# A change to a kernel

A Trainium2 kernel in raw Bass. Each change is traced through the code before it is run; then its result is given, and at the end why.

## The inputs

From the reference program:

~~~python
kernel_name = 'mk_lm_tower_d1_tok_ids1024_r4_af2e3e'
~~~

The reference program's inputs, by name, type and shape:

~~~text
x: int32 [16, 256]
L0_tok_w: float32 [50257, 256]
L0_attn_cos: float32 [512, 128]
L0_attn_sin: float32 [512, 128]
L0_attn_Wq: float32 [256, 1024]
L0_attn_Wk: float32 [256, 3072]
L0_attn_Wv: float32 [256, 3072]
L0_attn_Wb: float32 [256, 24]
L0_attn_Wa: float32 [256, 8]
L0_attn_A_log: float32 [8]
L0_attn_dt_bias: float32 [8]
L0_attn_conv_q: float32 [1024, 4]
L0_attn_conv_k: float32 [3072, 4]
L0_attn_conv_v: float32 [3072, 4]
L0_attn_Wg: float32 [256, 1024]
L0_attn_rms_weight: float32 [128]
L0_attn_Wo: float32 [1024, 256]
L0_ffn_router_w: float32 [8, 256]
L0_ffn_w1: float32 [8, 256, 1024]
L0_ffn_b1: float32 [8, 1024]
L0_ffn_w2: float32 [8, 1024, 256]
L0_ffn_b2: float32 [8, 256]
~~~

## The kernel

This version passes the check below. Parts that the changes do not touch are left out, as marked.

~~~python
from contextlib import ExitStack
import concourse.bass as bass
from concourse import mybir
ALU = mybir.AluOpType
ACT = mybir.ActivationFunctionType
F32 = mybir.dt.float32
BF16 = mybir.dt.bfloat16
I32 = mybir.dt.int32
AX_X = mybir.AxisListType.X
P = 128
B, T, D = 16, 256, 256
N = B * T
H, HD, NH, CS = 8, 128, 3, 4
KD_ = D // P
E, F = 8, 1024
CAP = -(-3 * N // (2 * E))
C = 32
NC_ = T // C
R = NH * C
CB = B * C
IT = H * NC_
LEVELS = 5
TT = 2 * NH + 1
QT = NH
GATE = TT
G_MIN = -104.0
# ... lines 27 to 35 stand in the diff
          rms_weight, wo, router_w, w1, b1, w2, b2, out):
    with ExitStack() as ctx:
        def sem(name):
            return ctx.enter_context(nc.semaphore(name))
        h_dram = nc.dram_tensor("h_dram", [N, D], F32, kind="Internal").ap()
        o_dram = nc.dram_tensor("o_dram", [H, P, B, T], F32, kind="Internal").ap()
        xe_dram = nc.dram_tensor("xe_dram", [TRASH + N, D], F32, kind="Internal").ap()
        ye_dram = nc.dram_tensor("ye_dram", [TRASH, D], F32, kind="Internal").ap()
        ident = ctx.enter_context(nc.sbuf_tensor("ident", [P, P], F32))
        with ExitStack() as attn:
# ... lines 46 to 49 left out
            t["glog"] = sb("glog", [C, (IT + 1) * B])
            t["beta"] = sb("beta", [R, IT * B])
            t["neg_eg"] = sb("neg_eg", [R, IT * B])
            t["keep"] = sb("keep", [P, IT + 1])
            t["start"] = sb("start", [P, IT + 1])
            t["tri"] = sb("tri", [C, C])
            t["suf3"] = sb("suf3", [C, P])
            t["ones"] = sb("ones", [P, P])
# ... lines 58 to 70 left out
def embed(nc, t, ident, x, w_tok, wb, wa, a_log, dt_bias, h_dram, xe_dram, sem):
    QN = 4
    QT_ = NT // QN
    with ExitStack() as ctx:
# ... lines 75 to 97 left out
        pg = ctx.enter_context(nc.psum_tensor("pg", [P, 2, 512], F32))
# ... lines 99 to 141 left out
        def _(pool):
# ... lines 143 to 148 left out
            def step(ins):
                cnt[0] += 1
                ins.then_inc(s_cst, 1)
# ... lines 152 to 181 left out
        def _(dve):
            done = [0]
            def step(ins):
                done[0] += 1
                ins.then_inc(s_v, 1)
# ... lines 187 to 198 left out
            for q in range(QN):
# ... lines 200 to 205 left out
                dve.tensor_scalar(stat[:, 2, qs], stat[:, 0, qs], 0.0, None, ALU.mult).then_inc(s_cent, 1)
                dve.wait_ge(s_sq, q + 1)
                dve.tensor_reduce(stat[:, 1, qs], sq[:, :, :], AX_X, ALU.add).then_inc(s_var, 1)
                dve.wait_ge(s_sd, q + 1)
                step(dve.reciprocal(stat[:, 3, qs], stat[:, 2, qs]))
                dve.tensor_tensor(xn[:, qs, :], xn[:, qs, :],
                                  stat[:, 3, qs].unsqueeze(2).to_broadcast([P, QT_, D]),
                                  ALU.mult).then_inc(s_xn, 1)
# ... lines 214 to 216 left out
            beta = t["beta"].rearrange("p (h m) -> p h m", h=H)
# ... lines 218 to 227 left out
            dve.tensor_scalar(soft[:, 4, :], soft[:, 3, :], -1.0, None, ALU.add).then_inc(s_gv, 1)
# ... lines 229 to 241 left out
            step(dve.tensor_scalar(t["beta"][:, :], t["beta"][:, :], 0.5, 0.5, ALU.mult, ALU.add))
            step(dve.reciprocal(t["beta"][:, :], t["beta"][:, :]))
            dve.wait_ge(s_eg, 2)
            step(dve.tensor_scalar(t["neg_eg"][:, :], t["neg_eg"][:, :], -1.0, None, ALU.mult))
# ... lines 246 to 252 left out
        def _(act):
# ... lines 254 to 271 left out
            act.activation(expa[:, :], alog[:, :], ACT.Exp).then_inc(s_ga, 1)
            act.wait_ge(s_gv, 1)
            act.activation(soft[:, 2, :], soft[:, 1, :], ACT.Exp).then_inc(s_ga, 1)
            act.wait_ge(s_ga, 2)
            act.activation(soft[:, 1, :], soft[:, 2, :], ACT.Ln, bias=one32[:, :]).then_inc(s_ga, 1)
            act.activation(t["beta"][:, :], t["beta"][:, :], ACT.Exp, scale=-1.0).then_inc(s_ga, 1)
            for m in range(2):
                act.wait_ge(s_g, NC_ + m + 1)
                act.activation(t["neg_eg"][:, m * 512:(m + 1) * 512], pg[0:R, m, :],
                               ACT.Exp).then_inc(s_eg, 1)
        @block.tensor
        def _(pe):
# ... lines 284 to 297 left out
            for c in range(NC_):
                if c >= 2:
                    pe.wait_ge(s_gc, c - 1)
                for k in range(KD_):
                    mm = pe.matmul(pg[0:C, c % 2, :], wab[:, k, :], t["xnT"][:, k, c, :],
                                   start=(k == 0), stop=(k == KD_ - 1))
                mm.then_inc(s_g, 1)
# ... lines 305 to 310 left out
def attention(nc, t, ident, wq, wk, wv, wg, conv_q, conv_k, conv_v, o_dram, sem):
    with ExitStack() as ctx:
        def sb(name, shape, dt=F32):
            return ctx.enter_context(nc.sbuf_tensor(name, shape, dt))
        w_h = sb("w_h", [P, KD_, TT + 1, P])
        cw = sb("cw", [P, TT, CS])
        raw = sb("raw", [P, TT, B, C + CS - 1])
        cv = sb("cv", [P, TT, B, C])
        kq = sb("kq", [P, B, NH + 1, C])
        vq = sb("vq", [P, B, NH, C])
        ksq = sb("ksq", [P, B, NH, C])
        qsq = sb("qsq", [P, CB])
        gtri = sb("gtri", [C, B, C])
        ed = sb("ed", [P, B, C])
        sdn = sb("sdn", [P, B])
        dt_ = sb("dt_", [R, B, NH + 1, C])
        up = sb("up", [P, B, NH + 1, C])
        u0 = sb("u0", [R, B, R])
# ... lines 329 to 332 left out
        state = sb("state", [P, B, HD])
        vs = sb("vs", [R, B, HD])
        kd = sb("kd", [R, B, HD])
        xs = sb("xs", [P, B, HD])
        gate_n = sb("gate_n", [P, CB])
        gate = sb("gate", [P, CB])
        osq = sb("osq", [P, CB])
        rt = sb("rt", [P, CB])
        og = sb("og", [P, CB])
        sm = sb("sm", [R, 6, B])
        sdec = sb("sdec", [P, B])
        tok = sb("tok", [C, 2, B])
        tok2 = sb("tok2", [C, B // 2, C])
        ps = lambda name, shape: ctx.enter_context(nc.psum_tensor(name, shape, F32))
# ... lines 347 to 349 left out
        tb = ps("tb", [P, 2, 512])
        ta = ps("ta", [P, 2, 512])
        GW = [wa_, wb_]
        GT = [ta, tb]
        KKB = [wa_, wb_, tb[:, 0, :], tb[:, 1, :]]
# ... lines 355 to 366 stand in the diff
        NTOK = 4
        def lo_hi(ap3, lev, half):
            w = 1 << lev
            return ap3.rearrange("p b (m two w) -> p b m two w", two=2, w=w)[:, :, :, half, :]
        block = ctx.enter_context(nc.Block())
        @block.sync
        def _(sp):
            def load_head(h):
                for k in range(KD_):
                    rowsl = slice(k * P, (k + 1) * P)
                    for src, t0, n in ((wk, 0, NH), (wv, NH + 1, NH)):
                        v = src[rowsl, :].rearrange("p (i h c) -> p i h c", i=NH, h=H)
                        for i in range(NH):
                            sp.dma_start(w_h[:, k, t0 + i, :], v[:, i, bass.ds(h, 1), :].rearrange(
                                "p a c -> p (a c)")).then_inc(S["w"], 16)
                    for src, t0 in ((wq, QT), (wg, GATE)):
                        v = src[rowsl, :].rearrange("p (h c) -> p h c", h=H)
                        sp.dma_start(w_h[:, k, t0, :], v[:, bass.ds(h, 1), :].rearrange(
                            "p a c -> p (a c)")).then_inc(S["w"], 16)
                for src, t0, n in ((conv_k, 0, NH), (conv_q, QT, 1), (conv_v, NH + 1, NH)):
                    v = src.rearrange("(i h p) w -> p i h w", i=n, h=H)
# ... lines 388 to 397 stand in the diff
                    store(h, c, h * NC_ + c)
                load_head(h + 1)
                store(h, NC_ - 1, h * NC_ + NC_ - 1)
            with sp.Fori(0, NC_ - 1) as c:
# ... lines 402 to 408 stand in the diff
            def item(kind, a, base, k, it, chunk):
                bank = pj[:, k % 2, :]
                if not (it is None and k < 2):
                    pe.wait_ge(S["item_out"], base + k - 1)
# ... lines 413 to 420 stand in the diff
                        mm = pe.matmul(bank, w_h[:, h2, tile, :], chunk(h2),
                                       start=(h2 == 0), stop=(h2 == KD_ - 1))
                else:
                    src = kq if kind == "kn" else vq
                    for j in range(4):
# ... lines 426 to 431 stand in the diff
            with pe.Fori(0, IT) as it:
                base = it * NS + N0
                nxt = (it + 1) % NC_
                def chunk(h2):
                    return t["xnT"][:, h2, bass.ds(nxt, 1), :].rearrange("p a c -> p (a c)")
                todo = [(k, *s) for k, s in enumerate(STREAM)]
                def stream(n):
                    for _ in range(n):
                        k, kind, a = todo.pop(0)
                        if kind == "c" and a == 0:
                            pe.wait_ge(S["w"], wneed)
                        item(kind, a, base, k, it, chunk)
# ... lines 444 to 449 stand in the diff
                mm.then_inc(S["norm"], 1)
                pe.wait_ge(S["silu"], (it + 1) * TT)
# ... lines 452 to 466 stand in the diff
                                          yt[:, 8 * g + j, :], ident[0:R, 0:R])
                    mm.then_inc(S["z0t"], 1)
                stream(2)
                for lev in range(LEVELS):
                    last = lev == LEVELS - 1
                    for g in range(2):
# ... lines 473 to 476 left out
                        for j in range(8):
                            b = 8 * g + j
                            mm = pe.matmul(GW[g][0:R, j * R // 2:(j + 1) * R // 2], up[0:R, b, 0:NH, :],
                                           lo_hi(zt, lev, 0)[:, b], start=True, stop=True)
                        mm.then_inc(S["p2"], 1)
                    stream(N_AFTER[lev][0])
                    for g in range(2):
# ... lines 484 to 486 left out
                        for j in range(8):
# ... lines 488 to 492 left out
                            mm = pe.matmul(GW[g][0:R, j * R // 2:(j + 1) * R // 2], lhs, rhs,
                                           start=True, stop=True)
                        mm.then_inc(S["zn"], 1)
                    stream(N_AFTER[lev][1])
                    if not last:
                        for g in range(2):
                            pe.wait_ge(S["zadd"], 2 * LEVELS * it + 2 * lev + g + 1)
                            for j in range(8):
                                mm = pe.transpose(GT[g][0:R, j // 4, (j % 4) * P:(j % 4) * P + R],
                                                  zt[:, 8 * g + j, :], ident[0:R, 0:R])
                            mm.then_inc(S["ytt"], 1)
                assert not todo
                for g in range(4):
                    for j in range(4):
                        b = 4 * g + j
                        mm = pe.matmul(KSB[g][:, j * HD:(j + 1) * HD], kq[:, b, :, :],
                                       state[:, b, :], start=True, stop=True)
                    mm.then_inc(S["ks"], 1)
                for g in range(4):
# ... lines 512 to 518 left out
                    for j in range(4):
                        b = 4 * g + j
                        mm = pe.matmul(XB[g][0:R, j * HD:(j + 1) * HD], yt[:, b, :], vs[:, b, :],
                                       start=True, stop=True)
                    mm.then_inc(S["x"], 1)
                pe.wait_ge(S["qs"], 4 * (it + 1))
                pe.wait_ge(S["small"], NSM * (it + 1))
                for g in range(4):
                    pe.wait_ge(S["xo"], 4 * it + g + 1)
                    for j in range(4):
                        b = 4 * g + j
                        mm = pe.matmul(o_ps[:, b * C:(b + 1) * C], xs[:, b, :], up[:, b, NH, :],
                                       start=True, stop=True)
                mm.then_inc(S["o"], 1)
                for g in range(4):
                    for j in range(4):
                        b = 4 * g + j
                        mm = pe.matmul(SUB[g][:, j * HD:(j + 1) * HD], kd[:, b, :], xs[0:R, b, :],
                                       start=True, stop=True)
                    mm.then_inc(S["su"], 1)
                pe.wait_ge(S["oqs"], it + 1)
                pe.matmul(rms_ps, t["one_d"][:, :], osq[:, :], start=True, stop=True).then_inc(S["rms"], 1)
        @block.scalar
        def _(act):
            def item(kind, a, base, k, it):
                bank = pj[:, k % 2, :]
                nxt = 0 if it is None else it + 1
                act.wait_ge(S["item"], base + k + 1)
                if kind == "d":
                    if it is not None:
                        act.wait_ge(S["dt"], it + 1)
# ... lines 550 to 557 stand in the diff
                    act.copy(raw[:, a, :, CS - 1:], bank)
# ... lines 559 to 569 stand in the diff
                else:
                    for j in range(4):
                        b = 4 * a + j
                        ins = act.mul(vs[:, b, :], bank[0:R, j * HD:(j + 1) * HD], sm[:, 4, b:b + 1])
                ins.then_inc(S["item_out"], 1)
            def silu(tile, it):
                nxt = 0 if it is None else it + 1
# ... lines 577 to 582 stand in the diff
                silu(tile, None)
            with act.Fori(0, IT) as it:
                base = it * NS + N0
                todo = [(k, *s) for k, s in enumerate(STREAM)]
                def stream(n):
# ... lines 588 to 597 stand in the diff
                    act.wait_ge(S["z0t"], 2 * it + g + 1)
                    act.copy(zt[:, 8 * g:8 * g + 8, :],
                             GT[g][0:R, :, :].rearrange("p k (j r) -> p (k j) r", r=P)[:, :, 0:R]
                             ).then_inc(S["z0"], 1)
                stream(2)
                for lev in range(LEVELS):
                    stream(N_AFTER[lev][0])
                    stream(N_AFTER[lev][1])
# ... lines 606 to 619 left out
                act.wait_ge(S["qsq"], 2 * it + 1)
                for tile in range(NH):
                    silu(tile, it)
                act.wait_ge(S["o"], it + 1)
                act.activation(osq[:, :], o_ps, ACT.Square).then_inc(S["osq"], 1)
                for tile in range(NH, TT):
                    silu(tile, it)
                act.wait_ge(S["rms"], it + 1)
                act.activation(rt[:, :], rms_ps, ACT.Sqrt, bias=t["eps_rms"][:, :]).then_inc(S["rt"], 1)
        @block.vector
        def _(dve):
            def halo(keep, n):
                dve.tensor_scalar(raw[:, :, :, 0:CS - 1].rearrange("p t b w -> p (t b) w"),
                                  raw[:, :, :, C:].rearrange("p t b w -> p (t b) w"),
                                  keep, None, ALU.mult).then_inc(S["halo"], 1)
            def conv(tile, it):
                base = 0 if it is None else it * NS + N0
                k = (FIRST if it is None else STREAM).index(("c", tile))
                nxt = 0 if it is None else it + 1
                dve.wait_ge(S["item_out"], base + k + 1)
                for i in range(CS - 2, -1, -1):
                    n = nxt * NCV + (CS - 1) * tile + (CS - 2 - i)
                    if i < CS - 2:
                        dve.wait_ge(S["conv"], n)
# ... lines 644 to 674 stand in the diff
                    for j in range(4):
                        b = 4 * g + j
                        ins = dve.scalar_tensor_tensor(
                            out=up[0:R, b, :, :], in0=KKB[g][0:R, j * P:(j + 1) * P].rearrange(
# ... lines 679 to 684 stand in the diff
                    dve.wait_ge(S["u0"], 2 * it + g + 1)
                    dve.tensor_reduce(tok[:, 0, bs], u0[0:C, bs, C:2 * C], AX_X, ALU.add).then_inc(S["tok"], 1)
                    dve.tensor_reduce(tok[:, 1, bs], u0[C:2 * C, bs, 2 * C:], AX_X, ALU.add
                                      ).then_inc(S["tok"], 1)
                    dve.wait_ge(S["tok"], nt + 2)
                    dve.tensor_tensor(tok[:, 0, bs], tok[:, 0, bs], tok[:, 1, bs], ALU.mult
                                      ).then_inc(S["tok"], 1)
                    dve.wait_ge(S["tok"], nt + 3)
                    dve.tensor_tensor(tok2[:, :, :], tok[:, 0, bs].unsqueeze(2).to_broadcast([C, 8, C]),
                                      ident[0:C, 0:C].unsqueeze(1).to_broadcast([C, 8, C]), ALU.mult
                                      ).then_inc(S["tok"], 1)
                    dve.wait_ge(S["tok"], nt + 4)
                    dve.wait_ge(S["yi"], 2 * it + g + 1)
                    dve.tensor_tensor(yt[0:C, bs, 2 * C:], yt[0:C, bs, 2 * C:], tok2[:, :, :],
                                      ALU.add).then_inc(S["y0"], 1)
                conv(0, it)
                conv(1, it)
                for lev in range(LEVELS):
                    last = lev == LEVELS - 1
                    for g in range(2):
# ... lines 705 to 708 left out
                        if last:
                            w = C // 2
                            dve.tensor_tensor(
                                lo_hi(p2l, lev, 0)[:, 8 * g:8 * g + 8],
                                src.rearrange("p j (m w) -> p j m w", w=w),
                                mask.rearrange("p j (m w) -> p j m w", w=w), ALU.mult).then_inc(S["p2m"], 1)
                        else:
                            dve.tensor_tensor(p2[:, 8 * g:8 * g + 8, :], src, mask,
                                              ALU.mult).then_inc(S["p2m"], 1)
                    if lev == 0:
                        conv(2, it)
                    for g in range(2):
# ... lines 721 to 725 left out
                        dve.tensor_tensor(
                            dst, GW[g][0:R, 0:4 * R].rearrange("p (j m w) -> p j m w", j=8, w=w), dst,
                            ALU.add).then_inc(S["zadd"], 1)
                    if lev < 4:
                        conv(lev + 3, it)
# ... lines 731 to 743 stand in the diff
                        b = 4 * g + j
                        ins = dve.scalar_tensor_tensor(
# ... lines 746 to 755 stand in the diff
                g = t["glog"][:, 0:B] if it is None else t["glog"][:, bass.ds((it + 1) * B, B)]
                pool.tensor_tensor(gtri[:, :, :], g.unsqueeze(2).to_broadcast([C, B, C]),
                                   t["tri"][:, :].unsqueeze(1).to_broadcast([C, B, C]),
                                   ALU.mult).then_inc(S["gtri"], 1)
            def make_dt(base, it):
                k = (FIRST if it is None else STREAM).index(("d", 0))
                pool.wait_ge(S["item_out"], base + k + 1)
                if it is not None:
                    pool.wait_ge(S["up"], 4 * (it + 1))
# ... lines 765 to 787 stand in the diff
                    pool.wait_ge(S["up"], 4 * it + 2 * g + 2)
# ... lines 789 to 809 stand in the diff
    GT_ = G * P
    with ExitStack() as ctx:
        def sb(name, shape, dt=F32):
            return ctx.enter_context(nc.sbuf_tensor(name, shape, dt))
        wo_s = sb("wo_s", [P, H, D])
# ... lines 815 to 839 left out
        pr = [ctx.enter_context(nc.psum_tensor(f"pr{u}", [P, G, D], F32)) for u in range(2)]
        tp = ctx.enter_context(nc.psum_tensor("tp", [P, KD_, 512], F32))
        lp = ctx.enter_context(nc.psum_tensor("lp", [P, 512], F32))
        cp = ctx.enter_context(nc.psum_tensor("cp", [P, 512], F32))
# ... lines 844 to 846 left out
        s_c, s_ws, s_pr, s_hs, s_keep, s_v = (sem("c_" + n) for n in ("c", "ws", "pr", "hs", "keep", "v"))
# ... lines 848 to 860 left out
        def _(sp):
            sp.dma_start(wo_s[:, :, :], wo.rearrange("(h p) n -> p h n", h=H)).then_inc(s_w, 16)
            sp.dma_start(rw[:, :], rms_weight.unsqueeze(1)).then_inc(s_w, 16)
            def load(g, u):
                for hh in range(H):
                    src = o_dram[hh].rearrange("p (g b) t -> p g (b t)", b=GT_ // T)
                    sp.dma_start(o_in[:, u, hh, :], src[:, bass.ds(g, 1), :].rearrange(
                        "p a c -> p (a c)")).then_inc(s_in[u], 16)
                sp.dma_start(h_in[:, u, :, :], h_v[bass.ds(g, 1)].rearrange(
# ... lines 870 to 880 left out
        def _(pool):
            n = [0]
            def step(ins):
                n[0] += 1
                ins.then_inc(s_c, 1)
                pool.wait_ge(s_c, n[0])
            step(pool.memset(trif[:, :], 1.0))
            step(pool.affine_select(out=trif[:, :], in_=trif[:, :], compare_op=ALU.is_ge, fill=0.0, base=0,
                                    pattern=[[1, P]], channel_multiplier=-1))
            step(pool.iota(rank[:, :], [[-1, E]], base=E, channel_multiplier=0,
                           allow_small_or_imprecise_dtypes=True))
            step(pool.iota(ebase[:, :], [[CAP, E]], base=0, channel_multiplier=0,
# ... lines 893 to 895 left out
            def body(g, u, more):
                pool.wait_ge(s_hs, g + 3)
                pool.sem_inc(s_passed, 1)
                pool.tensor_copy(k["h2"][:, bass.ds(g * G, G), :], hs[:, :, :]).then_inc(s_keep, 1)
                pool.wait_ge(s_slot, g + 1)
                pool.sem_inc(s_passed, 1)
# ... lines 902 to 905 left out
                pool.sem_inc(s_sent, 1)
            groups(pool, body)
        @block.tensor
        def _(pe):
            def project(g, u):
                pe.wait_ge(s_in[u], GROUP_IN * (g // 2 + 1))
                pe.wait_ge(s_hs, g + 1)
                for j in range(G):
                    for hh in range(H):
                        mm = pe.matmul(pr[u][:, j, :], o_in[:, u, hh, j * P:(j + 1) * P], wo_s[:, hh, :],
                                       start=(hh == 0), stop=(hh == H - 1))
                mm.then_inc(s_pr, 1)
# ... lines 918 to 922 left out
            def body(g, u, more):
# ... lines 924 to 926 left out
                for kk in range(KD_):
                    for j in range(G):
                        mm = pe.transpose(tp[:, kk, j * P:(j + 1) * P], xc[:, u, j, kk * P:(kk + 1) * P],
                                          ident[:, :])
                mm.then_inc(s_tr, 1)
                pe.wait_ge(s_xt, g + 1)
                for j in range(G):
                    for kk in range(KD_):
                        mm = pe.matmul(lp[:, j * E:(j + 1) * E], xT[:, kk, j * P:(j + 1) * P], rt_w[:, kk, :],
                                       start=(kk == 0), stop=(kk == KD_ - 1))
                mm.then_inc(s_lg, 1)
# ... lines 938 to 942 left out
                for i in range(G):
                    mm = pe.matmul(cp[:, G * E:(G + 1) * E], onesb[:, :], ohb[:, i, :],
                                   start=(i == 0), stop=(i == G - 1))
                mm.then_inc(s_pos, 1)
            groups(pe, body)
        @block.scalar
        def _(act):
            act.wait_ge(s_w, 32)
            for hh in range(H):
                ins = act.mul(wo_s[:, hh, :], wo_s[:, hh, :], rw[:, 0:1])
            ins.then_inc(s_ws, 1)
            act.wait_ge(s_ws, 2)
            def body(g, u, more):
# ... lines 956 to 963 left out
                act.activation(ex[:, :, :], lg[:, :, :], ACT.Exp).then_inc(s_ex, 1)
            groups(act, body)
        @block.vector
        def _(dve):
            dve.sem_inc(s_hs, 2)
            dve.sem_inc(s_keep, 1)
            dve.sem_inc(s_sent, 2)
# ... lines 971 to 981 left out
            def body(g, u, more):
                m = [0]
                def step(ins):
                    m[0] += 1
                    ins.then_inc(s_v, 1)
# ... lines 987 to 990 left out
                dve.tensor_tensor(hs[:, :, :], pr[u][:, :, :], h_in[:, u, :, :], ALU.add).then_inc(s_hs, 1)
# ... lines 992 to 995 left out
                dve.tensor_tensor(xc[:, u, :, :], hs[:, :, :], bc(st[:, 0, :], D), ALU.add).then_inc(s_cen, 1)
                dve.wait_ge(s_sq, g + 1)
                dve.tensor_reduce(st[:, 1, :], sq[:, :, :], AX_X, ALU.add).then_inc(s_var, 1)
                dve.wait_ge(s_sd, g + 1)
                step(dve.reciprocal(st[:, 3, :], st[:, 2, :]))
                dve.tensor_tensor(xc[:, u, :, :], xc[:, u, :, :], bc(st[:, 3, :], D), ALU.mult).then_inc(s_xn, 1)
# ... lines 1002 to 1032 left out
                dve.tensor_tensor(slot[:, u, :], sc[:, 5, :], tr, ALU.add).then_inc(s_slot, 1)
                assert m[0] == NV, m[0]
            groups(dve, body)
def experts(nc, ident, w1, b1, w2, b2, xe_dram, ye_dram, sem):
    JT = CAP // P
    FT = F // P
    HALF = CAP // 2
    with ExitStack() as ctx:
# ... lines 1041 to 1051 left out
        tp = ctx.enter_context(nc.psum_tensor("d_tp", [P, 2, 512], F32))
        hp = ctx.enter_context(nc.psum_tensor("hp", [P, 4, 512], F32))
# ... lines 1054 to 1083 left out
        def _(pe):
            pe.wait_ge(s_one, 1)
            with pe.Fori(0, E // 2) as i:
                for u in range(2):
                    e = i * 2 + u
                    pe.wait_ge(s_in[u], i * NL + NL)
                    for q in range(NTR):
                        pe.wait_ge(s_xt, e * NTR + (q + 1))
                        for j4 in range(4):
                            kk, j = divmod(4 * q + j4, JT)
                            mm = pe.transpose(tp[:, q % 2, j4 * P:(j4 + 1) * P],
                                              xe[:, u, j, kk * P:(kk + 1) * P], ident[:, :])
                        mm.then_inc(s_tr, 1)
                    pe.wait_ge(s_xt, e * NTR + (NTR + 2))
                    for f in range(FT):
                        for half in range(2):
                            q = 2 * f + half
                            pe.wait_ge(s_g, e * NH2 + (q + 1))
                            for kk in range(KD_):
                                mm = pe.matmul(hp[:, q % 4, 0:HALF], w1s[:, u, kk, f * P:(f + 1) * P],
                                               xT[:, kk, half * HALF:(half + 1) * HALF],
                                               start=(kk == 0), stop=(kk == KD_ - 1))
                            mm.then_inc(s_h, 1)
# ... lines 1107 to 1115 left out
        def _(act):
            act.sem_inc(s_g, 4)
# ... lines 1118 to 1131 left out
        def _(dve):
            dve.memset(one[:, :], 1.0).then_inc(s_one, 1)
            dve.sem_inc(s_xt, 2)
            dve.sem_inc(s_ye, 2)
            for u in range(2):
                dve.sem_inc(s_out[u], 16)
# ... lines 1138 to 1148 left out
def combine(nc, k, ye_dram, out, sem):
    Q = 4
    QN = NT // Q
    with ExitStack() as ctx:
# ... lines 1153 to 1164 left out
        def _(dve):
            for q in range(Q):
                qs = slice(q * QN, (q + 1) * QN)
                dve.wait_ge(s_y[q], 16 * QN)
                dve.tensor_tensor(yr[:, qs, :], yr[:, qs, :],
                                  k["weight"][:, qs].unsqueeze(2).to_broadcast([P, QN, D]),
                                  ALU.mult).then_inc(s_m, 1)
                dve.wait_ge(s_m, q + 1)
                dve.tensor_tensor(yr[:, qs, :], yr[:, qs, :], k["h2"][:, qs, :], ALU.add).then_inc(s_a, 1)
# ... lines 1174 to 1198 left out
~~~

## The check

Each version is built for the chip and then run in the instruction-level simulator with its race detector on. The run must end, and the outputs must be finite and agree with the reference within bounds. A version can fail by a data race, a semaphore race, a deadlock, NaN or inf, wrong values, a read of memory that it has not written, or a refusal by the build. The simulator fills memory that was never written with NaN and refuses most reads of bytes that still belong to an earlier tile.

## Change 1, to the kernel above

~~~diff
--- before.py
+++ after.py
@@ -27,9 +27,9 @@
 LN_EPS, L2_EPS, RMS_EPS = 1e-5, 1e-6, 1e-5
 NT = N // P
 TRASH = E * CAP
-STREAM = [("c", 0), ("c", 1), ("d", 0), ("s", 0), ("kn", 0), ("c", 2), ("kn", 1), ("c", 3), ("kn", 2),
+STREAM = [("d", 0), ("c", 0), ("c", 1), ("c", 2), ("kn", 0), ("kn", 1), ("c", 3), ("kn", 2),
           ("kn", 3), ("c", 4), ("vn", 0), ("c", 5), ("vn", 1), ("c", 6), ("vn", 2), ("vn", 3), ("g", 0)]
-FIRST = [s for s in STREAM if s[0] in "dscg"]
+FIRST = [s for s in STREAM if s[0] in "dcg"]
 N0, NS = len(FIRST), len(STREAM)
 N_AFTER = [(1, 1), (1, 1), (1, 1), (1, 1), (1, 0)]
 def build(nc, x, w_tok, wq, wk, wv, wb, wa, a_log, dt_bias, conv_q, conv_k, conv_v, wg,
@@ -355,12 +355,12 @@
         KSB = [tb[:, 0, :], tb[:, 1, :], ta[:, 0, :], ta[:, 1, :]]
         XB = [wa_, wb_, tb[:, 0, :], tb[:, 1, :]]
         SUB = [ta[:, 1, :], wa_, wb_, tb[:, 0, :]]
-        o_ps, rms_ps, n_ps = ta[:, 0, :], tb[:, 1, :], ta[:, 1, :]
+        o_ps, rms_ps, n_ps, s_ps = ta[:, 0, :], tb[:, 1, :], ta[:, 1, :], ta[:, 1, B:2 * B]
         S = {n: sem("m_" + n) for n in (
             "w", "item", "item_out", "norm", "kkp", "z0t", "qs", "tok", "p2", "zn", "ytt", "ks", "x",
             "o", "su", "rms", "small", "up", "y0", "p2m", "zadd", "r", "state", "halo", "conv", "rr",
             "t1", "sn", "z0", "y", "xo", "silu", "osq", "oqs", "rt", "gtri", "dt", "ksq", "qsq",
-            "gate", "u0", "yi", "og", "stored", "passed")}
+            "gate", "dsum", "sdn", "u0", "yi", "og", "stored", "passed")}
         W_DMAS = 2 * 8 + 3
         NSM = 7
         NCV = (CS - 1) * TT
@@ -388,10 +388,10 @@
                     sp.dma_start(cw[:, t0:t0 + n, :], v[:, :, bass.ds(h, 1), :].rearrange(
                         "p i a w -> p i (a w)"), allow_slow_non_contiguous=True).then_inc(S["w"], 16)
             def store(h, c, it):
-                sp.wait_ge(S["og"], it + 1)
+                sp.wait_ge(S["og"], it + 2)
                 sp.dma_start(o_dram[bass.ds(h, 1), :, :, bass.ds(c * C, C)].rearrange("a p b t -> (a p) b t"),
                              og[:, :].rearrange("p (b t) -> p b t", b=B)).then_inc(S["stored"], 16)
-            sp.sem_inc(S["stored"], 16)
+            sp.sem_inc(S["stored"], 32)
             load_head(0)
             with sp.Fori(0, H - 1) as h:
                 with sp.Fori(0, NC_ - 1) as c:
@@ -402,7 +402,7 @@
                 store(H - 1, c, (H - 1) * NC_ + c)
             load_head(0)
             store(H - 1, NC_ - 1, IT - 1)
-            sp.wait_ge(S["stored"], 16 * (IT + 1))
+            sp.wait_ge(S["stored"], 16 * (IT + 2))
             sp.wait_ge(S["w"], 16 * W_DMAS * (H + 1))
         @block.tensor
         def _(pe):
@@ -413,8 +413,6 @@
                 if kind == "d":
                     pe.wait_ge(S["gtri"], 1 if it is None else it + 2)
                     mm = pe.matmul(bank, t["suf3"][:, :], gtri[:, :, :], start=True, stop=True)
-                elif kind == "s":
-                    mm = pe.matmul(bank[:, 0:B], t["ones"][0:C, :], gtri[:, :, C - 1], start=True, stop=True)
                 elif kind in "cg":
                     tile = a if kind == "c" else GATE
                     for h2 in range(KD_):
@@ -426,6 +424,11 @@
                         mm = pe.transpose(bank[0:R, j * HD:(j + 1) * HD],
                                           src[:, 4 * a + j, 0:NH, :], ident[:, :])
                 mm.then_inc(S["item"], 1)
+            def sum_chunk(nxt):
+                pe.wait_ge(S["gtri"], nxt + 1)
+                pe.matmul(s_ps, t["ones"][0:C, :], gtri[:, :, C - 1], start=True, stop=True
+                          ).then_inc(S["dsum"], 1)
+            sum_chunk(0)
             pe.wait_ge(S["w"], 16 * W_DMAS)
             for k, (kind, a) in enumerate(FIRST):
                 item(kind, a, 0, k, None, lambda h2: t["xnT"][:, h2, 0, :])
@@ -444,6 +447,8 @@
                 wneed = ((it + 1) // NC_ + 1) * (16 * W_DMAS)
                 pe.wait_ge(S["ksq"], it + 1)
                 pe.wait_ge(S["state"], it * 4 + 1)
+                pe.wait_ge(S["sdn"], it + 1)
+                sum_chunk(it + 1)
                 for b in range(B):
                     mm = pe.matmul(n_ps[0:R, b:b + 1], ksq[:, b, :, :], t["ones"][:, 0:1],
                                    start=True, stop=True)
@@ -452,15 +457,19 @@
                 for g in range(4):
                     if g == 3:
                         pe.wait_ge(S["sn"], it + 1)
+                    else:
+                        pe.wait_ge(S["state"], it * 4 + 2 + g)
                     for j in range(4):
                         b = 4 * g + j
                         mm = pe.matmul(KKB[g][0:R, j * P:(j + 1) * P], kq[:, b, 0:NH, :],
                                        kq[:, b, :, :], start=True, stop=True)
                     mm.then_inc(S["kkp"], 1)
-                stream(6)
+                stream(5)
                 for g in range(2):
                     if g == 1:
                         stream(1)
+                    if g == 0:
+                        pe.wait_ge(S["sdn"], it + 2)
                     pe.wait_ge(S["y0"], 2 * it + g + 1)
                     for j in range(8):
                         mm = pe.transpose(GT[g][0:R, j // 4, (j % 4) * P:(j % 4) * P + R],
@@ -550,8 +559,6 @@
                         act.wait_ge(S["small"], NSM * (it + 1))
                     bias = t["start"][:, 0:1] if it is None else t["start"][:, bass.ds(nxt, 1)]
                     ins = act.activation(ed[:, :, :], bank, ACT.Exp, bias=bias)
-                elif kind == "s":
-                    ins = act.activation(sdn[:, :], bank[:, 0:B], ACT.Exp)
                 elif kind == "c":
                     if a == 0:
                         act.wait_ge(S["halo"], 1 if it is None else it + 2)
@@ -559,11 +566,11 @@
                     ins = act.mul(cv[:, a, :, :], bank, cw[:, a, CS - 1:CS])
                 elif kind == "g":
                     if it is not None:
-                        act.wait_ge(S["gate"], it + 1)
+                        act.wait_ge(S["gate"], it + 2)
                     ins = act.activation(gate_n[:, :], bank, ACT.Silu)
                 elif kind == "kn":
                     if a == 0:
-                        act.wait_ge(S["small"], NSM * it + 4)
+                        act.wait_ge(S["small"], NSM * (it + 1))
                     for j in range(4):
                         b = 4 * a + j
                         ins = act.mul(kd[:, b, :], bank[0:R, j * HD:(j + 1) * HD], sm[:, 3, b:b + 1])
@@ -577,6 +584,10 @@
                 act.wait_ge(S["conv"], nxt * NCV + (CS - 1) * (tile + 1))
                 dst = kq[:, :, tile, :] if tile <= QT else vq[:, :, tile - QT - 1, :]
                 act.activation(dst, cv[:, tile, :, :], ACT.Silu).then_inc(S["silu"], 1)
+            def chunk_decay(nxt):
+                act.wait_ge(S["dsum"], nxt + 1)
+                act.activation(sdn[:, :], s_ps, ACT.Exp).then_inc(S["sdn"], 1)
+            chunk_decay(0)
             for k, (kind, a) in enumerate(FIRST):
                 item(kind, a, 0, k, None)
             for tile in range(TT):
@@ -588,10 +599,11 @@
                     for _ in range(n):
                         k, kind, a = todo.pop(0)
                         item(kind, a, base, k, it)
-                act.wait_ge(S["small"], NSM * it + 1)
+                act.wait_ge(S["small"], NSM * it + 4)
                 act.activation(sm[:, 4, :], sm[:, 0, :], ACT.Sqrt).then_inc(S["sn"], 1)
                 act.wait_ge(S["sn"], it + 1)
-                stream(6)
+                chunk_decay(it + 1)
+                stream(5)
                 for g in range(2):
                     if g == 1:
                         stream(1)
@@ -644,31 +656,45 @@
                     dve.scalar_tensor_tensor(out=cv[:, tile, :, :], in0=raw[:, tile, :, i:i + C],
                                              scalar=cw[:, tile, i:i + 1], in1=cv[:, tile, :, :],
                                              op0=ALU.mult, op1=ALU.add).then_inc(S["conv"], 1)
+            def scale_outputs(n):
+                dve.wait_ge(S["rt"], n + 1)
+                dve.reciprocal(rt[:, :], rt[:, :]).then_inc(S["rr"], 1)
+                dve.wait_ge(S["rr"], n + 1)
+                dve.tensor_tensor(rt[:, :], o_ps, rt[:, :], ALU.mult).then_inc(S["t1"], 1)
+            def make_ksq(nxt):
+                dve.wait_ge(S["silu"], nxt * TT + NH)
+                dve.tensor_tensor(ksq[:, :, :, :], kq[:, :, 0:NH, :], kq[:, :, 0:NH, :],
+                                  ALU.mult).then_inc(S["ksq"], 1)
             dve.memset(p2l[:, :, :], 0.0)
-            dve.memset(state[:, :, :], 0.0).then_inc(S["state"], 1)
+            dve.memset(o_ps, 0.0)
+            dve.memset(rt[:, :], 1.0).then_inc(S["rt"], 1)
+            dve.memset(state[:, :, :], 0.0).then_inc(S["state"], 4)
             dve.memset(raw[:, :, :, 0:CS - 1], 0.0).then_inc(S["halo"], 1)
             dve.wait_ge(S["w"], 16 * W_DMAS)
             for tile in range(TT):
                 conv(tile, None)
+            make_ksq(0)
             with dve.Fori(0, IT) as it:
                 base = it * NSM
                 cols = bass.ds(it * B, B)
                 dve.wait_ge(S["conv"], NCV * (it + 1))
                 halo(t["keep"][:, bass.ds(it + 1, 1)], it)
-                dve.wait_ge(S["norm"], it + 1)
-                dve.tensor_scalar(sm[:, 0, :], n_ps[0:R, 0:B], L2_EPS, None, ALU.add).then_inc(S["small"], 1)
-                dve.wait_ge(S["small"], base + 1)
-                dve.reciprocal(sm[:, 1, :], sm[:, 0, :]).then_inc(S["small"], 1)
-                dve.wait_ge(S["small"], base + 2)
-                dve.tensor_tensor(sm[:, 2, :], sm[:, 1, :], t["beta"][:, cols], ALU.mult).then_inc(S["small"], 1)
-                dve.wait_ge(S["small"], base + 3)
-                dve.tensor_tensor(sm[:, 3, :], sm[:, 2, :], ed[0:R, :, C - 1], ALU.mult).then_inc(S["small"], 1)
-                dve.tensor_copy(sm[:, 5, :], t["neg_eg"][:, cols]).then_inc(S["small"], 1)
-                dve.tensor_scalar(sdec[:, :], sdn[:, :], t["keep"][:, bass.ds(it, 1)], None, ALU.mult
-                                  ).then_inc(S["small"], 1)
                 dve.tensor_tensor(up[R:, :, NH, :], ed[R:, :, :],
                                   ident[R:, R:].unsqueeze(1).to_broadcast([C, B, C]),
                                   ALU.mult).then_inc(S["small"], 1)
+                dve.tensor_copy(sm[:, 5, :], t["neg_eg"][:, cols]).then_inc(S["small"], 1)
+                dve.wait_ge(S["state"], 4 * (it + 1))
+                dve.wait_ge(S["sdn"], it + 1)
+                dve.tensor_scalar(sdec[:, :], sdn[:, :], t["keep"][:, bass.ds(it, 1)], None, ALU.mult
+                                  ).then_inc(S["small"], 1)
+                dve.wait_ge(S["norm"], it + 1)
+                dve.tensor_scalar(sm[:, 0, :], n_ps[0:R, 0:B], L2_EPS, None, ALU.add).then_inc(S["small"], 1)
+                dve.wait_ge(S["small"], base + 4)
+                dve.reciprocal(sm[:, 1, :], sm[:, 0, :]).then_inc(S["small"], 1)
+                dve.wait_ge(S["small"], base + 5)
+                dve.tensor_tensor(sm[:, 2, :], sm[:, 1, :], t["beta"][:, cols], ALU.mult).then_inc(S["small"], 1)
+                dve.wait_ge(S["small"], base + 6)
+                dve.tensor_tensor(sm[:, 3, :], sm[:, 2, :], ed[0:R, :, C - 1], ALU.mult).then_inc(S["small"], 1)
                 dve.wait_ge(S["dt"], it + 1)
                 for g in range(4):
                     dve.wait_ge(S["kkp"], 4 * it + g + 1)
@@ -679,6 +705,7 @@
                                 "p (i c) -> p i c", c=C),
                             scalar=sm[:, 2, b:b + 1], in1=dt_[:, b, :, :], op0=ALU.mult, op1=ALU.mult)
                     ins.then_inc(S["up"], 1)
+                scale_outputs(it)
                 for g in range(2):
                     bs = slice(8 * g, 8 * g + 8)
                     nt = NTOK * (2 * it + g)
@@ -731,13 +758,14 @@
                 for g in range(4):
                     dve.wait_ge(S["ks"], 4 * it + g + 1)
                     if g == 0:
-                        dve.wait_ge(S["item_out"], it * NS + N0 + NS - 2)
+                        dve.wait_ge(S["item_out"], it * NS + N0 + NS - 1)
                     for j in range(4):
                         b = 4 * g + j
                         ins = dve.scalar_tensor_tensor(
                             out=vs[:, b, :], in0=KSB[g][0:R, j * HD:(j + 1) * HD],
                             scalar=sm[:, 5, b:b + 1], in1=vs[:, b, :], op0=ALU.mult, op1=ALU.add)
                     ins.then_inc(S["r"], 1)
+                make_ksq(it + 1)
                 for g in range(4):
                     dve.wait_ge(S["su"], 4 * it + g + 1)
                     for j in range(4):
@@ -746,10 +774,7 @@
                             out=state[:, b, :], in0=state[:, b, :], scalar=sdec[:, b:b + 1],
                             in1=SUB[g][:, j * HD:(j + 1) * HD], op0=ALU.mult, op1=ALU.add)
                     ins.then_inc(S["state"], 1)
-                dve.wait_ge(S["rt"], it + 1)
-                dve.reciprocal(rt[:, :], rt[:, :]).then_inc(S["rr"], 1)
-                dve.wait_ge(S["rr"], it + 1)
-                dve.tensor_tensor(rt[:, :], o_ps, rt[:, :], ALU.mult).then_inc(S["t1"], 1)
+            scale_outputs(IT)
         @block.gpsimd
         def _(pool):
             def make_gtri(it):
@@ -765,23 +790,17 @@
                 pool.tensor_tensor(dt_[:, :, :, :], ed[0:R, :, :].unsqueeze(2).to_broadcast([R, B, NH + 1, C]),
                                    t["dmask"][:, :, :].unsqueeze(1).to_broadcast([R, B, NH + 1, C]),
                                    ALU.mult).then_inc(S["dt"], 1)
-            def make_ksq(nxt):
-                pool.wait_ge(S["silu"], nxt * TT + NH)
-                pool.tensor_tensor(ksq[:, :, :, :], kq[:, :, 0:NH, :], kq[:, :, 0:NH, :],
-                                   ALU.mult).then_inc(S["ksq"], 1)
+            def gate_outputs(n):
+                pool.wait_ge(S["stored"], 16 * (n + 1))
+                pool.wait_ge(S["t1"], n + 1)
+                pool.tensor_tensor(og[:, :], rt[:, :], gate[:, :], ALU.mult).then_inc(S["og"], 1)
             make_gtri(None)
             make_dt(0, None)
-            make_ksq(0)
+            pool.memset(gate[:, :], 0.0).then_inc(S["gate"], 1)
             with pool.Fori(0, IT) as it:
                 base = it * NS + N0
-                pool.wait_ge(S["silu"], (it + 1) * TT)
-                pool.wait_ge(S["norm"], it + 1)
-                pool.tensor_tensor(qsq[:, :].rearrange("p (b c) -> p b c", c=C), kq[:, :, QT, :], kq[:, :, QT, :],
-                                   ALU.mult).then_inc(S["qsq"], 1)
-                pool.wait_ge(S["qsq"], 2 * it + 1)
-                pool.sem_inc(S["passed"], 1)
-                pool.tensor_scalar(qsq[:, :], qsq[:, :], RMS_EPS * HD * HD, None, ALU.mult
-                                   ).then_inc(S["qsq"], 1)
+                pool.wait_ge(S["item"], it * NS + 1)
+                pool.wait_ge(S["dsum"], it + 1)
                 make_gtri(it)
                 for g in range(2):
                     bs = slice(8 * g, 8 * g + 8)
@@ -789,21 +808,27 @@
                     pool.tensor_tensor(u0[:, bs, :], up[0:R, bs, 0:NH, :].rearrange("p b i c -> p b (i c)"),
                                        t["mask0"][:, :].unsqueeze(1).to_broadcast([R, 8, R]),
                                        ALU.mult).then_inc(S["u0"], 1)
-                pool.wait_ge(S["stored"], 16 * (it + 1))
-                pool.sem_inc(S["passed"], 1)
-                pool.tensor_copy(gate[:, :], gate_n[:, :]).then_inc(S["gate"], 1)
-                for g in range(2):
-                    bs = slice(8 * g, 8 * g + 8)
                     pool.wait_ge(S["u0"], 2 * it + g + 1)
                     pool.tensor_tensor(yt[:, bs, :], u0[:, bs, :],
                                        ident[0:R, 0:R].unsqueeze(1).to_broadcast([R, 8, R]),
                                        ALU.add).then_inc(S["yi"], 1)
+                pool.wait_ge(S["gate"], it + 1)
+                gate_outputs(it)
+                pool.wait_ge(S["og"], it + 1)
+                pool.sem_inc(S["passed"], 1)
+                pool.tensor_copy(gate[:, :], gate_n[:, :]).then_inc(S["gate"], 1)
+                pool.tensor_tensor(qsq[:, :].rearrange("p (b c) -> p b c", c=C), kq[:, :, QT, :], kq[:, :, QT, :],
+                                   ALU.mult).then_inc(S["qsq"], 1)
+                pool.wait_ge(S["qsq"], 2 * it + 1)
+                pool.sem_inc(S["passed"], 1)
+                pool.tensor_scalar(qsq[:, :], qsq[:, :], RMS_EPS * HD * HD, None, ALU.mult
+                                   ).then_inc(S["qsq"], 1)
                 make_dt(base, it)
-                make_ksq(it + 1)
                 pool.wait_ge(S["osq"], it + 1)
+                pool.wait_ge(S["qsq"], 2 * (it + 1))
                 pool.tensor_tensor(osq[:, :], osq[:, :], qsq[:, :], ALU.add).then_inc(S["oqs"], 1)
-                pool.wait_ge(S["t1"], it + 1)
-                pool.tensor_tensor(og[:, :], rt[:, :], gate[:, :], ALU.mult).then_inc(S["og"], 1)
+            pool.wait_ge(S["gate"], IT + 1)
+            gate_outputs(IT)
 def project_and_route(nc, k, ident, wo, rms_weight, router_w, h_dram, o_dram, xe_dram, sem):
     G = 4
     NG = NT // G
~~~

### Trace

Step 1. The hunks, in order.
- STREAM and FIRST: drop "s", put "d" first. N0 becomes 9 and NS becomes 17.
- New `s_ps` in `ta[:, 1, 16:32]`; semaphores `dsum` and `sdn`.
- sp: `store` waits `og` it+2, `stored` is seeded with 32, and the final wait becomes IT+2.
- PE: `sum_chunk`, graded `state` waits, `stream(5)`, an `sdn` wait before z0t.
- Act: `chunk_decay`, new `gate` and `small` waits.
- DVE: `scale_outputs` one trip late, `make_ksq` taken over, memsets of `o_ps` and `rt`, a `state` seed of 4, `small` reordered.
- Pool: `gate_outputs` one trip late, `make_ksq` gone, qsq moved, the `silu` and `norm` waits gone.

Step 2. Stream counts. The loop takes 5+1+2+(2+2+2+2+1) = 17 items on both PE and act, so `assert not todo` holds. FIRST is d, seven c and g, which is 9.

Step 3. Do the `pj` banks still alternate? `bank = pj[:, k % 2, :]` restarts at k=0 each trip. NS and N0 are now odd, so g0 (k=16, or k=8 in FIRST) uses bank 0 and the next d0 also uses bank 0. The item wait at k=0 is `item_out >= base - 1`, which leaves g0 uncounted. Another line must cover it. PE passes `wait_ge(S["silu"], (it + 1) * TT)` before kkp and so before d0. Those silu instructions follow g0's activation on act, whose queue is strict FIFO according to the Trainium skill's PSUM page. At it=0 this is silu>=7 after FIRST; at it=1 it is 14. For k=1, `item_out >= base` covers everything earlier. The overlap is closed by the silu wait, not by the item wait.

Step 4. `gtri`. make_gtri(it) waits `item >= 17*it + 1` and `dsum >= it + 1`. The last d0 reader is FIRST's (count 1) or trip it-1's (count 17*it-7), both covered. sum_chunk(it) is covered by dsum. On PE, sum_chunk(it+1) needs gtri it+2, which pool makes without needing anything from PE's trip it. No cycle. The last trip reads glog block 64 of 65.

Step 5. `s_ps` and bank ta1. sum_chunk(it+1) waits sdn it+1 (old value read) and state 4it+1. With the seed of 4, trip it-1 ends at 4+4it, and 4it+1 means its update g=0, which read SUB[0]=ta1, has finished. DVE reads n_ps and increments small to 7it+4; act waits for that before chunk_decay, so the two reads of ta1 do not overlap. PE next writes ta1 at z0t g=0, after `sdn >= it + 2`. Norm matmuls with start=True clear bits, not the data in columns 16 to 31.

Step 6. kkp banks. g=0 writes wa_ (SUB[1]) after state 4it+2, g=1 writes wb_ after 4it+3, g=2 writes tb0 after 4it+4. g=3 writes tb1, where rms_ps was; its `sn` increment comes after act's rt activation. At it=0 the seed 4 meets each. ks reads all of state after the 4it+4 wait.

Step 7. `small`. The new order is up, sm5, sdec, sm0, sm1, sm2, sm3: seven increments. DVE waits base+4, +5, +6 before the dependent operations; act's Sqrt waits 7it+4, which is sm0. chunk_decay overwrites sdn after sdec, the third. kn0 and d0 wait for all seven.
The `up[R:]` write now precedes the norm wait. Its old reader is PE's o matmul, which precedes the su matmuls that DVE waited on (4it) in trip it-1. Its source `ed` is covered by conv(6)'s item_out wait, since d0 is k=0.

Step 8. Late outputs. scale_outputs(0) reads the memset o_ps and rt; `rt >= 1` comes from the memset of rt, issued after that of o_ps. In trip it it reads trip it-1's o_ps in ta0. PE overwrites ta0 at z0t g=0 only after y0, a later DVE instruction. Act rewrites rt after rms, which needs `oqs` from pool after gate_outputs(it) and its `og` wait. So rt is safe.

Step 9. `og` and `stored`. gate_outputs(n) holds output n-1 and gives og n+1; store(it) waits it+2, which matches. Before write n, store n-2 must be complete: 32+16(n-1) = 16(n+1), exactly the wait. n=0 and 1 use the seed. At the end IT stores give 16(IT+2), and the final scale and gate calls supply og IT+1.

Step 10. Does head loading hang? At it=7 PE blocks at c0 for w of head 1. load_head(1) follows store(0,6), which needs og 8, that is gate_outputs(7) in trip 7. That needs up, u0, t1 and gate 8: kkp is before the stream, sn needs only small 4, and scale_outputs(7) needs rt 8 from trip 6. None needs c0. The last w_h and cw readers finished in trip 6. The head proceeds.

Step 11. Pool without its silu wait. gate_n and kq QT are read after `up`, which needs kkp, which needs silu (it+1)*TT. Act's g0 waits gate it+2, given by the copy. qsq is rewritten after up, so after PE's oqs wait. yt is rewritten after up, past the old x matmuls. gate is overwritten after og it+1.

Step 12. make_ksq(it+1) on DVE. The norm reads of ksq are over (norm was waited for). It waits silu 7(it+1)+3; act's first NH silus need conv and `qsq >= 2it+1`, and precede act's o wait. Act lines 606 to 619 are not shown. By the printed part DVE has already issued all of r, which x depends on, so no printed cycle appears.
The vs wait becomes base+16, covering vn3 at k=15.

Step 13. Operand legality. scale_outputs has one PSUM input; pool touches only SBUF. `.then_inc(S["state"], 4)` on a memset is unusual: the Trainium skill's overview says compute semaphores increment by 1. Whether the builder refuses a larger step is not shown; `sem_inc` with 2, 4 and 16 passes, but that is a different instruction. This remains a residual risk.

Step 14. No printed line leads to a failure. The riskiest new access is d0's write into pj bank 0 just after g0, closed by PE's silu wait. The forecast is a pass, with the increment of 4 and the hidden act lines as the remaining doubts.

Verdict before the run: it passes the check (chance of passing: 82 in 100).

### Result

The version passed the check.

## Why change 1 passed

A near version failed with a data race:

~~~text
RaceCondition: Single-core race (core 0)
WRITE(sdec) without proper synchronization with prior op READ(sdec) which is DVE instruction #191, but this WRITE is only synchronized with DVE instructions through #189.
Prior Instruction I-2001 : DVE TensorScalarPtr wait:S[m_su]>=R[DVE_tmp_1749] out=[dt.float32@state_set:[[2048, 128], [1, 128]]] in=[dt.float32@state_set:[[2048, 128], [1, 128]], dt.float32@sdec_set:[[16, 128], [1, 1]], dt.float32@ta_set+512:[[1024, 128], [1, 128]]] op0=AluOpType.mult reverse0=False op1=AluOpType.add reverse1=False apply_transpose=False is_tensor_scalar_addr=False is_scalar_tensor_tensor=True is_tensor_tensor_scan=False negate_second_output=False 
[cut]
~~~

From that version to this one (the hunks that bear on the fault; 11 others are left out):

~~~diff
--- before.py
+++ after.py
@@ -670,10 +680,12 @@
                 dve.wait_ge(S["conv"], NCV * (it + 1))
                 halo(t["keep"][:, bass.ds(it + 1, 1)], it)
-                dve.tensor_scalar(sdec[:, :], sdn[:, :], t["keep"][:, bass.ds(it, 1)], None, ALU.mult
-                                  ).then_inc(S["small"], 1)
                 dve.tensor_tensor(up[R:, :, NH, :], ed[R:, :, :],
                                   ident[R:, R:].unsqueeze(1).to_broadcast([C, B, C]),
                                   ALU.mult).then_inc(S["small"], 1)
                 dve.tensor_copy(sm[:, 5, :], t["neg_eg"][:, cols]).then_inc(S["small"], 1)
+                dve.wait_ge(S["state"], 4 * (it + 1))
+                dve.wait_ge(S["sdn"], it + 1)
+                dve.tensor_scalar(sdec[:, :], sdn[:, :], t["keep"][:, bass.ds(it, 1)], None, ALU.mult
+                                  ).then_inc(S["small"], 1)
                 dve.wait_ge(S["norm"], it + 1)
                 dve.tensor_scalar(sm[:, 0, :], n_ps[0:R, 0:B], L2_EPS, None, ALU.add).then_inc(S["small"], 1)
~~~

`sdec` is one buffer, read by all four groups of state updates at the end of a trip and rewritten early in the next. This change moves that rewrite ahead of `dve.wait_ge(S["norm"], it + 1)`.

In the old kernel `norm` covered it. PE waited for `state` at `it * 4 + 1`, which with a seed of 1 meant all four groups. With the seed of 4 the same value means group 0 only, so `norm` would no longer be enough.

What holds now is `dve.wait_ge(S["state"], 4 * (it + 1))`, ahead of the write with only the `sdn` wait between them. The seed of 4 plus 4·it increments gives exactly that value after the last group of trip it-1.

The near version wrote `sdec` straight after `halo`, with neither wait. Its message names the WRITE of `sdec` against a READ in DVE #191, while the write was synchronized only through #189. The prior instruction waits on `m_su`, reads `sdec` and reads `ta_set+512`, which is the start of `SUB[0]`: the update for b = 0 in group 0.

The rule comes from the message and the Vector engine page: program order on DVE does not by itself order overlapping accesses. That page measures read-after-write; the write-after-read case here rests on the checker's message. Harm on a chip was not run.

The trace in hindsight. The forecast was right, but no step tested the access that broke the near version. Step 7 set `chunk_decay`'s overwrite of `sdn` against the `sdec` write, yet never set the `sdec` write against the previous trip's state updates, nor named `dve.wait_ge(S["state"], 4 * (it + 1))`. Step 6 counted the same semaphore correctly for the banks and `state`, so the needed number was at hand.

The counts 9 and 17, 17·it-7, 7it+4 and 16(IT+2) recount correctly.

Step 12 rested partly on left-out act lines. The pass settles step 13's doubt for the build and simulator: `.then_inc(S["state"], 4)` on a memset is accepted. It also settles the hidden act lines of step 12 for the simulator.

To carry over. When a DVE write to a reused buffer is moved ahead of a wait, or a semaphore's seed changes, list that buffer's last readers on the same engine and recount which wait value covers the last of them.
